# A change to a kernel

A Trainium2 kernel in raw Bass. Each change is traced through the code before it is run; then its result is given, and at the end why.

## The inputs

The reference program's inputs, by name, type and shape:

~~~text
x: float32 [128, 32, 128]
ctx_1024: float32 [128, 257, 128]
mask_BxS2_bk0: bool [128, 257]
mask_Bx1x1xS2_if1: int32 [128, 1, 1, 257]
L0_xattn_g1: float32 [128]
L0_xattn_b1: float32 [128]
L0_xattn_g2: float32 [128]
L0_xattn_b2: float32 [128]
L0_xattn_Wq: float32 [128, 1024]
L0_xattn_Wkv: float32 [128, 2048]
L0_xattn_Wout: float32 [1024, 128]
L0_attn_W_in: float32 [128, 128]
L0_attn_b_in: float32 [128]
L0_attn_W_gate: float32 [128, 128]
L0_attn_b_gate: float32 [128]
L0_attn_forget_lambda: float32 [128]
L0_ffn_w_gate: float32 [384, 128]
L0_ffn_w_up: float32 [384, 128]
L0_ffn_w_down: float32 [128, 384]
L1_xattn_W_q: float32 [128, 128]
L1_xattn_b_q: float32 [128]
L1_xattn_W_k: float32 [128, 128]
L1_xattn_b_k: float32 [128]
L1_xattn_W_v: float32 [128, 128]
L1_xattn_b_v: float32 [128]
L1_xattn_W_o: float32 [128, 128]
L1_xattn_b_o: float32 [128]
L1_attn_W_qkv: float32 [128, 384]
L1_attn_b_qkv: float32 [384]
L1_attn_W_proj: float32 [128, 128]
L1_attn_b_proj: float32 [128]
L1_ffn_gate_w: float32 [16, 128]
L1_ffn_w_gate_up: float32 [16, 128, 128]
L1_ffn_w_down: float32 [16, 64, 128]
L1_ffn_shared_w_gate: float32 [352, 128]
L1_ffn_shared_w_up: float32 [352, 128]
L1_ffn_shared_w_down: float32 [128, 352]
L1_ffn_shared_gate_w: float32 [1, 128]
~~~

## The kernel

This version passes the check below. Parts that the changes do not touch are left out, as marked.

~~~python
from contextlib import ExitStack
import numpy as np
import concourse.bass as bass
from concourse import mybir
F32 = mybir.dt.float32
BF16 = mybir.dt.bfloat16
F32R = mybir.dt.float32r
U8 = mybir.dt.uint8
I32 = mybir.dt.int32
ALU = mybir.AluOpType
ACT = mybir.ActivationFunctionType
AX = mybir.AxisListType
ds = bass.ds
P = 128
B, L, D = 128, 32, 128
N_CTX = 257
TOK = B * L
TILES = TOK // P
BPT = P // L
CH = 512
CHUNKS = TOK // CH
H = 16
DH0 = 64
DH1 = D // H
# ... lines 25 to 31 stand in the diff
NEG1 = 1e9
RNE = 12582912.0
QMAX = 32767.0
FF0 = 384
FB0 = FF0 // P
WBLK = 32
E_N, E_FF = 16, 64
PAIRS = E_N // 2
SH_FF = 352
SH_BLOCKS = [(0, 128), (128, 128), (256, 96)]
HI, LO = 0, 1
PASSES = ((LO, HI), (HI, LO), (HI, HI))
even = lambda n: n + n % 2
# ... lines 45 to 48 left out
def ln_stats(k, stack, name, extra=None):
    nc = k.nc
    n = TILES + (extra is not None)
    tile = lambda part: stack.enter_context(nc.sbuf_tensor(f"{name}_{part}", [P, n], F32))
    stats = k.stats[:, 0:n]
    mean, rstd, twice = tile("mean"), tile("rstd"), tile("twice")
    mean_sum, mean_diff, var, var_eps, inv, error, inner = (tile(part) for part in (
        "mean_sum", "mean_diff", "var", "var_eps", "inv", "error", "inner"))
    chain, inv_ready, root_ready = k.sem(f"{name}_chain"), k.sem(f"{name}_inv_ready"), k.sem(f"{name}_root_ready")
    with nc.Block() as block:
        @block.vector
        def _(dve):
# ... lines 61 to 63 left out
            first = int(extra is not None)
# ... lines 65 to 67 left out
            dve.wait_ge(chain, first + 3)
            nc.vector.tensor_scalar(mean[:], mean_sum[:], 0.5, None, ALU.mult).then_inc(chain, 1)
            nc.vector.scalar_tensor_tensor(mean_diff[:], mean_diff[:], 0.25, mean_diff[:], ALU.mult, ALU.mult).then_inc(chain, 1)
            dve.wait_ge(chain, first + 5)
            nc.vector.scalar_tensor_tensor(var[:], var[:], 1.0 / D, mean_diff[:], ALU.mult, ALU.add).then_inc(chain, 1)
            dve.wait_ge(chain, first + 6)
            def rsqrt(root, n, before):
                nc.vector.tensor_scalar(var_eps[:], var[:], EPS, None, ALU.add).then_inc(chain, 1)
                dve.wait_ge(chain, before + 1)
                nc.vector.reciprocal(inv[:], var_eps[:]).then_inc(inv_ready, 1)
# ... lines 78 to 85 left out
            if extra is not None:
                nc.vector.tensor_tensor(inner[:], rstd[:], rstd[:], ALU.mult).then_inc(chain, 1)
                dve.wait_ge(chain, first + 11)
                nc.vector.tensor_tensor(var[:], var[:], inner[:], ALU.mult).then_inc(chain, 1)
                dve.wait_ge(chain, first + 12)
                rsqrt(twice, 2, first + 12)
                nc.vector.tensor_tensor(twice[:], twice[:], rstd[:], ALU.mult).then_inc(chain, 1)
                dve.wait_ge(chain, first + 17)
# ... lines 94 to 99 left out
def layer_norm_T(k, name, yT):
    nc = k.nc
    with ExitStack() as stack:
# ... lines 103 to 105 left out
        z_ready, turned, copied = k.sem(f"{name}_z_ready"), k.sem(f"{name}_turned"), k.sem(f"{name}_copied")
        with nc.Block() as block:
            @block.vector
            def _(dve):
                with dve.Fori(0, CHUNKS // 4) as g:
                    for i in range(4):
# ... lines 112 to 117 left out
                        last.then_inc(z_ready, 1)
# ... lines 119 to 138 left out
def setup(k, io):
    nc = k.nc
    keep = k.keep
    sb = lambda name, shape, dt=F32: keep.enter_context(nc.sbuf_tensor(name, shape, dt))
    k.x = sb("x", [P, TILES * D])
    k.stats = sb("stats", [P, TILES + 1, 6])
    k.ident = sb("ident", [P, P])
# ... lines 146 to 166 left out
    ROWS = 12
# ... lines 168 to 171 left out
    k.A, k.U = (k.xattn0_weights.enter_context(nc.sbuf_tensor(n, [P, H, P], F32)) for n in ("A", "U"))
    with ExitStack() as stack:
        tb = lambda name, shape, dt=F32: stack.enter_context(nc.sbuf_tensor(name, shape, dt))
        rows = tb("rows", [ROWS, D])
# ... lines 176 to 190 left out
        turned, copied = k.sem("weights_turned"), k.sem("weights_copied")
        stats_ready = k.sem("x_stats_ready")
        rows_ready, mask_ready, mask_stored = k.sem("shared_gate_row"), k.sem("mask_ready"), k.sem("mask_stored")
        first = [(wkv0[:], io["L0_xattn_Wkv"]), (wq0[:], io["L0_xattn_Wq"]),
# ... lines 195 to 229 left out
        half = lambda t, h: t[DH0 * (h % 2):DH0 * (h % 2 + 1), h // 2, :]
        products = []
        for h in (0, 1, 8, 9):
            heads = range(h, h + 8, 2)
# ... lines 234 to 256 left out
        with nc.Block() as block:
# ... lines 258 to 285 left out
            def _(dve):
# ... lines 287 to 296 left out
                blocks = lambda a: a.rearrange("p j (n e) -> p (j n) e", e=WBLK)
# ... lines 298 to 347 left out
def wait(eng, sem, count):
    if not isinstance(count, int) or count > 0:
        eng.wait_ge(sem, count)
def wait_apart(k, eng, sem, count):
    eng.wait_ge(sem, count)
    eng.sem_inc(k.passed, 1)
# ... lines 354 to 361 left out
def live(g, j, ahead, n=B):
    return not isinstance(g, int) or 0 <= 8 * g + j + ahead < n
def xattn0_inputs(k, io, stack):
# ... lines 365 to 367 left out
    with ExitStack() as st:
        z2 = st.enter_context(nc.sbuf_tensor("lat_z2", [P, 2, 4, D], F32))
        lat = st.enter_context(nc.sbuf_tensor("lat_affine", [P, 2, 4, D], F32))
        tail = st.enter_context(nc.sbuf_tensor("ctx_tail_affine", [P, 2, D], F32))
        bank = [st.enter_context(nc.psum_tensor(f"lat_ps{u}", [P, CH], F32)) for u in range(2)]
        tail_ps = st.enter_context(nc.psum_tensor("lat_ps_tail", [P, P], F32))
        z2_ready, turned, copied = k.sem("lat_z2_ready"), k.sem("lat_turned"), k.sem("lat_copied")
        scaled, affine_ready, stored = k.sem("lat_scaled"), k.sem("lat_affine_ready"), [k.sem(f"lat_stored{u}") for u in range(2)]
        tail_z, tail_scaled, tail_turned, tail_stored = (k.sem(f"ctx_tail_{n}") for n in ("z", "scaled", "turned", "stored"))
# ... lines 377 to 379 left out
        with nc.Block() as block:
            @block.vector
            def _(dve):
                nc.vector.tensor_scalar(tail[:, 0, :], k.ctx_tail[:], mean[:, TILES:TILES + 1], rstd[:, TILES:TILES + 1],
                                        ALU.subtract, ALU.mult).then_inc(tail_z, 1)
                with dve.Fori(0, CHUNKS // 2) as g:
                    c = g * 2
                    for u in range(2):
# ... lines 388 to 395 left out
                        nc.vector.tensor_tensor(lat[:, u], z2[:, u], spread(k.g2), ALU.mult).then_inc(scaled, 1)
# ... lines 397 to 400 left out
            def _(pool):
                pool.wait_ge(tail_z, 1)
                nc.gpsimd.tensor_tensor(tail[:, 0, :], tail[:, 0, :], k.g1[:], ALU.mult).then_inc(tail_scaled, 1)
                pool.wait_ge(tail_scaled, 1)
                nc.gpsimd.tensor_tensor(tail[:, 1, :], tail[:, 0, :], k.b1[:], ALU.add).then_inc(tail_scaled, 1)
                with pool.Fori(0, CHUNKS // 2) as g:
                    c = g * 2
                    for u in range(2):
                        pool.wait_ge(scaled, c + (u + 1))
                        nc.gpsimd.tensor_tensor(lat[:, u], lat[:, u], spread(k.b2), ALU.add).then_inc(affine_ready, 1)
            @block.tensor
            def _(pe):
# ... lines 413 to 422 left out
                nc.tensor.transpose(tail_ps[:], tail[:, 1, :], k.ident[:]).then_inc(tail_turned, 1)
            @block.scalar
            def _(act):
                act.sem_inc(copied, 2)
                with act.Fori(0, CHUNKS // 2) as g:
                    c = g * 2
                    for u in range(2):
                        act.wait_ge(turned, c + (u + 3))
                        nc.scalar.activation(k.latT[:, ds((c + u) * CH, CH)], bank[u][:], ACT.Identity, bias=k.b2c,
                                             scale=k.g2c).then_inc(copied, 1)
                act.wait_ge(copied, CHUNKS + 2)
            @block.sync
            def _(sp):
                for u in range(2):
                    sp.sem_inc(stored[u], 16)
                with sp.Fori(0, CHUNKS // 2) as g:
                    c = g * 2
                    for u in range(2):
                        sp.wait_ge(affine_ready, c + (u + 1))
                        sp.dma_start(k.lat_dram[ds((c + u) * CH, CH), :].rearrange("(t p) d -> p t d", p=P),
                                     lat[:, u]).then_inc(stored[u], 16)
                sp.wait_ge(tail_scaled, 2)
                sp.dma_start(k.ctx_tail_dram, tail[:, 1, :]).then_inc(tail_stored, 16)
def xattn0(k, io):
    nc = k.nc
    with ExitStack() as stack:
        xattn0_inputs(k, io, stack)
        sb = lambda name, shape, dt=F32: stack.enter_context(nc.sbuf_tensor(name, shape, dt))
        psum = lambda name: stack.enter_context(nc.psum_tensor(name, [P, CH], F32))
        sem = k.sem
        raw = sb("a_raw", [P, 8, 2, D])
        stats, mv = sb("a_stats", [P, 2, 2, 6]), sb("a_mv", [P, 2, 2, 2])
        var, rstd = sb("a_var", [P, 2, 2]), sb("a_rstd", [P, 2, 2])
        z = sb("a_z", [P, 2, 2, D])
        xn = sb("a_xn", [P, 8, 2, D])
        tail = sb("a_tail", [P, 8, D])
        xnT = sb("a_xnT", [P, 2, 8, even(KEYS0)], F32R)
        kept = sb("a_kept", [P, 2, BPT, N_CTX], BF16)
        bias = sb("a_bias", [P, 8, KEYS0])
# ... lines 462 to 473 stand in the diff
        raw_loaded = [sem(f"a_raw_loaded{j}") for j in range(8)]
        kept_loaded = [sem(f"a_kept_loaded{u}") for u in range(2)]
        tail_loaded = [sem(f"a_tail_loaded{u}") for u in range(2)]
        stats_ready, mv_ready, var_ready, rstd_ready = sem("a_stats_ready"), sem("a_mv_ready"), sem("a_var_ready"), sem("a_rstd_ready")
        z_ready, scaled, xn_ready = sem("a_z_ready"), sem("a_scaled"), sem("a_xn_ready")
# ... lines 479 to 493 stand in the diff
        with nc.Block() as block:
            @block.sync
            def _(sp):
                def load_raw(g, j):
                    sp.dma_start(raw[:, j % 8], io["ctx_1024"][ds(g * 8 + j, 1), 0:2 * P, :].rearrange(
                        "b (t p) d -> p (b t) d", p=P)).then_inc(raw_loaded[j % 8], 16)
# ... lines 500 to 505 stand in the diff
                        wait(sp, z_ready, s + 1)
                        load_raw(g + 1, j)
# ... lines 508 to 522 stand in the diff
                    sp.wait_ge(stored, count)
                sp.wait_ge(zeroed, 1)
                run_steps(sp, step, LEAD)
# ... lines 526 to 549 stand in the diff
                        wait(pool, masked, s * 4 + 8 - 4)
                        lat = k.latT[:, ds((t + 2) * P, P)].rearrange("p (b l) -> p b l", l=L)
                        last = k.tailT[:, ds((t + 2) * BPT, BPT)].unsqueeze(2)
                        lat_half, last_half = ((lambda half, r=r: xnT[:, half, slots, r]) for r in (slice(2 * P, 2 * P + L), slice(KEYS0 - 1, KEYS0)))
                        nc.gpsimd.tensor_copy(lat_half(HI), lat)
                        nc.gpsimd.tensor_copy(last_half(HI), last).then_inc(keys_hi, 1)
                        wait_apart(k, pool, keys_hi, t + 3)
                        nc.gpsimd.tensor_tensor(lat_half(LO), lat, lat_half(HI), ALU.subtract)
                        nc.gpsimd.tensor_tensor(last_half(LO), last, last_half(HI), ALU.subtract)
                        wait_apart(k, pool, kept_loaded[u], (g + 2) * 16)
                        nc.gpsimd.tensor_scalar(bias[:, slots, 0:2 * P], kept[:, u, :, 0:2 * P], NEG0, -NEG0, ALU.mult, ALU.add)
                        nc.gpsimd.tensor_scalar(bias[:, slots, KEYS0 - 1:KEYS0], kept[:, u, :, 2 * P:N_CTX], NEG0, -NEG0,
                                                ALU.mult, ALU.add).then_inc(keys_ready, 1)
                run_steps(pool, step, LEAD)
# ... lines 564 to 628 stand in the diff
                        wait_apart(k, dve, x_added, t)
                        tile_stats(k, t - 1).then_inc(x_stats_ready, 1)
                dve.wait_ge(zeroed, 1)
                run_steps(dve, step, LEAD, LAG)
                dve.wait_ge(x_stats_ready, TILES)
# ... lines 634 to 676 stand in the diff
                            wait(act, proj_ready, t)
                        nc.scalar.activation(oT[:, :, b * L:(b + 1) * L].rearrange("p (f h) l -> p f h l", f=2),
                                             out_ps[:, :, 0:2 * P].rearrange("p f (h l) -> p f h l", l=L), ACT.Copy).then_inc(oT_ready, 1)
                run_steps(act, step, LEAD, LAG)
# ... lines 681 to 728 stand in the diff
                    t = tile_of(g, j)
                    wait(pe, q_copied, (t + ahead) * 4 + hg)
                    for h in range(4):
                        last = nc.tensor.matmul(q_ps[:, h * P:(h + 1) * P], k.A[:, 4 * hg + h, :],
                                                k.latT[:, ds((t + ahead) * P, P)], start=True, stop=True)
# ... lines 734 to 764 stand in the diff
                            last = nc.tensor.transpose(ctx_ps[:, kt * P:(kt + 1) * P], xn[:, n, kt, :], k.ident[:])
                        last.then_inc(ctx_turned, 1)
                    if here:
                        values(g, j, 1)
                        tail_values(g, j)
                run_steps(pe, step, LEAD, LAG)
    k.xattn0_weights.close()
def rglru0(k, io):
    nc = k.nc
    with ExitStack() as stack:
        sb = lambda name, shape: stack.enter_context(nc.sbuf_tensor(name, shape, F32))
        psum = lambda name: stack.enter_context(nc.psum_tensor(name, [P, CH], F32))
        sem = k.sem
# ... lines 778 to 780 left out
        ln_ps = [psum("r_ln0"), psum("r_ln1")]
        z_ready, ln_turned, ln_copied = sem("r_ln_z_ready"), sem("r_ln_turned"), sem("r_ln_copied")
# ... lines 783 to 786 left out
        in_ps, rec_ps = [psum("r_in0"), psum("r_in1")], [psum("r_rec0"), psum("r_rec1")]
        hT_ps = [psum("r_hT0"), psum("r_hT1")]
        gates_done, gates_read, chain = sem("r_gates_done"), sem("r_gates_read"), sem("r_softplus_chain")
        with nc.Block() as block:
            @block.tensor
            def _(pe):
# ... lines 793 to 798 left out
                for c in range(CHUNKS):
                    pe.wait_ge(z_ready, c + 1)
# ... lines 801 to 808 left out
            def _(act):
                def gates(c):
# ... lines 811 to 813 left out
                    nc.scalar.activation(alpha[:, cols], rec_ps[c % 2][:], ACT.Sigmoid, bias=k.b_gate).then_inc(gates_read, 1)
                act.wait_ge(chain, 1)
                nc.scalar.activation(sp_[:, 1:2], sp_[:, 0:1], ACT.Exp, scale=-1.0).then_inc(chain, 1)
                for c in range(CHUNKS):
                    act.wait_ge(ln_turned, c + 1)
                    nc.scalar.activation(yT[:, c * CH:(c + 1) * CH], ln_ps[c % 2][:], ACT.Copy).then_inc(ln_copied, 1)
# ... lines 820 to 824 left out
                nc.scalar.activation(alpha[:], alpha[:], ACT.Exp, scale=sp_[:, 5:6]).then_inc(gates_read, 1)
                act.wait_ge(gates_read, CHUNKS + 1)
            @block.vector
            def _(dve):
                size, e, q, q2, t, rate = (sp_[:, j:j + 1] for j in range(6))
                nc.vector.scalar_tensor_tensor(size, k.lam, -1.0, k.lam, ALU.mult, ALU.max).then_inc(chain, 1)
                for c in range(CHUNKS):
# ... lines 832 to 836 left out
                    last.then_inc(z_ready, 1)
# ... lines 838 to 840 left out
                nc.vector.reciprocal(q, q).then_inc(chain, 1)
# ... lines 842 to 856 left out
        squared, rooted, beta_ready, drive_ready, cleared, scanned, turned, added = (
            sem(f"r_{n}") for n in ("squared", "rooted", "beta_ready", "drive_ready", "cleared", "scanned", "turned", "added"))
# ... lines 859 to 930 left out
def tensor_scale(k, name, stack, maxima, factor=None):
# ... lines 932 to 934 left out
    chain, turned = k.sem(f"{name}_chain"), k.sem(f"{name}_turned")
    with ExitStack() as st:
        rows = st.enter_context(nc.sbuf_tensor(f"{name}_rows", [P, n, P], F32))
        rows_ps = st.enter_context(nc.psum_tensor(f"{name}_rows_ps", [P, CH], F32))
        with nc.Block() as block:
            @block.vector
            def _(dve):
# ... lines 942 to 947 left out
                scaled = 3
                if factor is not None:
                    nc.vector.tensor_scalar(q[:, 1], q[:, 1], factor, None, ALU.mult).then_inc(chain, 1)
                    scaled = 4
# ... lines 952 to 966 left out
def ffn0(k, io):
    nc = k.nc
    with ExitStack() as stack:
        sb = lambda name, shape: stack.enter_context(nc.sbuf_tensor(name, shape, F32))
        sem = k.sem
# ... lines 972 to 975 left out
        W = 2 * CH
        ITEMS = FB0 * TOK // W
        part = sb("f_part", [P, 3, W])
        gs_max, o_max = sb("f_gs_max", [P, 1, ITEMS]), sb("f_o_max", [P, 1, ITEMS])
        [(step, inv)] = tensor_scale(k, "f_y", stack, yT[:].unsqueeze(1))
        with ExitStack() as st:
# ... lines 982 to 985 left out
            scaled, y_ready, y_hi, y_lo, w_hi, w_lo = (sem(f"f_{n}") for n in ("y_scaled", "y_ready", "y_hi", "y_lo", "w_hi", "w_lo"))
# ... lines 987 to 990 left out
            with nc.Block() as block:
                @block.scalar
                def _(act):
                    def scale(c):
# ... lines 995 to 1163 left out
        down_ps, turn_ps = ([stack.enter_context(nc.psum_tensor(f"f_{n}{u}", [P, CH], F32)) for u in range(2)] for n in ("down", "turn"))
        x_stats_ready, o_scaled, o_quantised, down_done, down_copied, turned, added = (
            sem(f"f_{n}") for n in ("x_stats_ready", "o_scaled", "o_quantised", "down_done", "down_copied", "turned", "added"))
# ... lines 1167 to 1229 left out
def xattn1(k, io):
    nc = k.nc
    sem = k.sem
    with ExitStack() as stack:
        sb = lambda name, shape, dt=F32: stack.enter_context(nc.sbuf_tensor(name, shape, dt))
        q_all = sb("b_q", [P, TOK])
        tailT = sb("b_tailT", [P, B])
        with ExitStack() as st:
# ... lines 1238 to 1241 left out
            z_ready, ln_turned, ln_copied = sem("b_ln_z_ready"), sem("b_ln_turned"), sem("b_ln_copied")
            tail, v_tail = (st.enter_context(nc.sbuf_tensor(n, [B, D], F32)) for n in ("b_tail", "b_v_tail"))
            q_ps = [st.enter_context(nc.psum_tensor(f"b_q_ps{u}", [P, CH], F32)) for u in range(2)]
            tail_ps, v_ps = (st.enter_context(nc.psum_tensor(n, [P, P], F32)) for n in ("b_tail_ps", "b_v_tail_ps"))
# ... lines 1246 to 1304 left out
        bias = sb("b_bias", [P, 8, N_CTX])
# ... lines 1306 to 1309 left out
        neg = sb("b_neg", [P, 2, GROUPS, N_CTX])
        nmax = sb("b_nmax", [P, 2, GROUPS])
        prob = sb("b_prob", [P, 4, GROUPS, N_CTX])
        rsum, rinv = sb("b_rsum", [P, 4, GROUPS]), sb("b_rinv", [P, 4, GROUPS])
        probT = sb("b_probT", [P, 2, CH])
# ... lines 1315 to 1317 left out
        oT_sum, oT = sb("b_oT_sum", [P, P]), sb("b_oT", [P, P])
        psum = lambda name: stack.enter_context(nc.psum_tensor(name, [P, CH], F32))
        score_ps = [psum(f"b_score{g}") for g in range(GROUPS)]
        turn_ps = [psum("b_turn0"), psum("b_turn1")]
        out_ps, in_ps = psum("b_out"), psum("b_in")
        proj_ps = out_ps[:, P:2 * P]
        raw_loaded = [sem(f"b_raw_loaded{j}") for j in range(8)]
        kept_loaded, v_rows_loaded = ([sem(f"b_{n}_loaded{u}") for u in range(2)] for n in ("kept", "v_rows"))
        in_turned, in_copied, keys_ready, q_ready = sem("b_in_turned"), sem("b_in_copied"), sem("b_tile_keys_ready"), sem("b_q_ready")
        k_done, k_ready, v_done, v_ready = (sem(f"b_{n}") for n in ("k_done", "k_ready", "v_done", "v_ready"))
        scored, masked, exped, rinv_ready = (sem(f"b_{n}") for n in ("scored", "masked", "exped", "rinv_ready"))
        turned, probT_ready = [sem(f"b_turned{n}") for n in range(2)], [sem(f"b_probT_ready{n}") for n in range(2)]
        out_ready, weight_ready, last_ready, own_ready, sum_ready, oT_ready, proj_ready, x_added = (
            sem(f"b_{n}") for n in ("out_ready", "weight_ready", "last_ready", "own_ready", "sum_ready", "oT_ready",
                                    "proj_ready", "x_added"))
        x_stats_ready, biased = sem("b_x_stats_ready"), sem("b_biased")
        LEAD, LAG = 5, 2
        def tile_of(g, j, ahead=0):
            return g * 2 + (j + ahead) // 4
# ... lines 1337 to 1456 left out
                def exp(g, j, grp):
                    s, n, par = g * 8 + j, (j + 2) % 4, j % 2
                    act.wait_ge(masked, s * 4 + (9 + grp))
                    nc.scalar.activation(prob[:, n, grp, :], neg[:, par, grp, :], ACT.Exp, bias=nmax[:, par, grp:grp + 1],
                                         scale=-1.0, accum_out=rsum[:, n, grp:grp + 1]).then_inc(exped, 1)
# ... lines 1462 to 1490 left out
                def score(g, j):
                    s, n, tile = g * 8 + j, (j + 2) % 4, (j + 2) // 4 % 2
                    pe.wait_ge(k_ready, s + 3)
                    if n == 0:
                        pe.wait_ge(q_ready, tile_of(g, j, 2) + 1)
                    wait(pe, masked, s * 4 + 8)
                    for grp in range(GROUPS):
                        rows = slice(grp * 32, grp * 32 + 32)
                        last = nc.tensor.matmul(score_ps[grp][:, 0:N_CTX], qbd[rows, tile, n], kT[rows, n, :], start=True, stop=True)
                    last.then_inc(scored, 1)
                def turn(g, j, kt):
                    for grp in range(GROUPS):
                        last = nc.tensor.transpose(turn_ps[kt][:, grp * P:(grp + 1) * P],
                                                   prob[:, j % 4, grp, kt * P:(kt + 1) * P], k.ident[:])
                    last.then_inc(turned[kt], 1)
                def values(g, j, kt):
                    s = g * 8 + j
                    pe.wait_ge(probT_ready[kt], s + 1)
                    for grp in range(GROUPS):
                        rows = slice(grp * 32, grp * 32 + 32)
                        last = nc.tensor.matmul(out_ps[rows, 0:P], v[:, j, kt, rows], probT[:, kt, grp * P:(grp + 1) * P],
                                                start=False, stop=(kt == 1), skip_group_check=True)
                    return last
# ... lines 1514 to 1577 left out
    sem = k.sem
    POOL_HEADS = 12
    with ExitStack() as stack:
        sb = lambda name, shape, dt=F32: stack.enter_context(nc.sbuf_tensor(name, shape, dt))
        psum = lambda name: stack.enter_context(nc.psum_tensor(name, [P, CH], F32))
# ... lines 1583 to 1588 left out
        rmax, rsum, rinv = sb("s_rmax", [P, H]), sb("s_rsum", [P, H]), sb("s_rinv", [P, 2, H])
        probT, out, oT = sb("s_probT", [P, GROUPS, P]), sb("s_out", [P, 2, D]), sb("s_oT", [P, P])
        query_row, mask_row = sb("s_query_row", [L, P], BF16), sb("s_mask_row", [L, H, L], BF16)
        y_ps, qk_ps, v_ps, turn_ps, out_ps, proj_ps = (psum(f"s_{n}_ps") for n in ("y", "qk", "v", "turn", "out", "proj"))
        score_ps = [psum("s_score0"), psum("s_score1")]
        rows_ready, z_ready, y_turned, y_ready, qk_done, q_ready, keys_ready, spread_pool, spread_act, v_done, v_ready, biased = (
            sem(f"s_{n}") for n in ("rows_ready", "z_ready", "y_turned", "y_ready", "qk_done", "q_ready", "keys_ready", "spread_pool",
                                    "spread_act", "v_done", "v_ready", "biased"))
        scored, max_ready, shift_ready, exped, sum_ready, rinv_ready, turned, probT_ready = (
            sem(f"s_{n}") for n in ("scored", "max_ready", "shift_ready", "exped", "sum_ready", "rinv_ready", "turned", "probT_ready"))
        out_done, out_ready, out_turned, oT_ready, proj_done, x_added = (
            sem(f"s_{n}") for n in ("out_done", "out_ready", "out_turned", "oT_ready", "proj_done", "x_added"))
        x_stats_ready = sem("s_x_stats_ready")
        LEAD, LAG = 5, 2
# ... lines 1603 to 1763 left out
        last = nc.tensor.matmul(out, w(a), x(b), start=(start and n == 0), stop=(stop and n == len(PASSES) - 1))
# ... lines 1765 to 1767 left out
    sem = k.sem
    GRP = CH // P
    with ExitStack() as stack:
        sb = lambda name, shape, dt=F32: stack.enter_context(nc.sbuf_tensor(name, shape, dt))
        psum = lambda name: stack.enter_context(nc.psum_tensor(name, [P, CH], F32))
        logitT = sb("mr_logitT", [E_N, 2, CH])
        logits, rest, marked, first, second = (sb(f"mr_{n}", [P, TILES, E_N]) for n in ("logits", "rest", "marked", "first", "second"))
# ... lines 1775 to 1779 left out
        routed, copied, turned, gathered, y_hi, y_lo, loaded, w_hi, w_lo = (
            sem(f"mr_{n}") for n in ("routed", "copied", "turned", "gathered", "y_hi", "y_lo", "loaded", "w_hi", "w_lo"))
# ... lines 1782 to 1790 left out
                def turn(c, u):
                    pe.wait_ge(gathered, c + (u + 1))
                    wait_apart(k, pe, copied, c + (u + 3))
                    for j in range(GRP):
                        last = nc.tensor.transpose(token_ps[u][:, j * E_N:(j + 1) * E_N], logitT[:, u, j * P:(j + 1) * P],
                                                   k.ident[0:E_N, 0:E_N])
                    last.then_inc(turned, 1)
# ... lines 1798 to 1933 left out
    sem = k.sem
# ... lines 1935 to 1937 left out
        sb = lambda name, shape: stack.enter_context(nc.sbuf_tensor(name, shape, F32))
# ... lines 1939 to 1957 left out
        psum = lambda name: stack.enter_context(nc.psum_tensor(name, [P, CH], F32))
        act_in, mul_in = ([psum(f"m_{n}{u}") for u in range(2)] for n in ("g", "h"))
        gated_ps, expert_ps, shared_ps, turn_ps = (psum(f"m_{n}") for n in ("gated", "expert", "shared", "turn"))
# ... lines 1961 to 1968 left out
        experts_copied, shared_taken, total_ready, turned, x_added = (
            sem(f"m_{n}") for n in ("experts_copied", "shared_taken", "total_ready", "turned", "x_added"))
        rows = lambda j: P if j < PAIRS else SH_BLOCKS[j - PAIRS][1]
# ... lines 1972 to 2124 left out
    def sem(name):
        k.in_use.append(nc.alloc_semaphore(name=name))
        return k.in_use[-1]
    k.sem = sem
    k.keep0 = nc.dram_tensor("keep0", [B, N_CTX], BF16, kind="Internal").ap()
    k.keep1 = nc.dram_tensor("keep1", [B, N_CTX], BF16, kind="Internal").ap()
    k.lat_dram = nc.dram_tensor("latents_normalised", [TOK, D], F32, kind="Internal").ap()
    k.ctx_tail_dram = nc.dram_tensor("ctx_tail_normalised", [B, D], F32, kind="Internal").ap()
# ... lines 2133 to 2176 left out
def kernel(**inputs):
# ... lines 2178 to 2183 left out
    for name, a in {**inputs, **constants()}.items():
# ... lines 2185 to 2188 left out
        io[name] = nc.dram_tensor(f"in_{name}", a.shape, _mybir.dt.from_np(a.dtype), kind="ExternalInput").ap()
# ... lines 2190 to 2193 left out
~~~

## The check

Each version is built for the chip and then run in the instruction-level simulator with its race detector on. The run must end, and the outputs must be finite and agree with the reference within bounds. A version can fail by a data race, a semaphore race, a deadlock, NaN or inf, wrong values, a read of memory that it has not written, or a refusal by the build. The simulator fills memory that was never written with NaN and refuses most reads of bytes that still belong to an earlier tile.

## Change 1, to the kernel above

~~~diff
--- before.py
+++ after.py
@@ -25,7 +25,7 @@
 GROUPS = 4
 HG = H // GROUPS
 KEYS0 = N_CTX + L
-TAIL0 = L + 1
+N_BLOCKS = 2 * P // L
 HALF = P // 2
 EPS = 1e-5
 NEG0 = 3e38
@@ -462,12 +462,12 @@
         qT = sb("a_qT", [P, 2, 2, BPT, H, L], F32R)
         neg = sb("a_neg", [P, GROUPS, KEYS0])
         nmax = sb("a_nmax", [P, 2, GROUPS])
-        prob = sb("a_prob", [P, 2, GROUPS, KEYS0])
-        prob_tail = sb("a_prob_tail", [P, 2, 2, 2, HALF])
+        prob = sb("a_prob", [P, 2, GROUPS, (N_BLOCKS + 2) * L])
+        blocks, tail_blocks = sb("a_blocks", [P, 2, 4, 2, GROUPS, L]), sb("a_tail_blocks", [P, 2, 2, GROUPS, L])
+        probT, tail_probT = sb("a_probT", [P, 2, 4, 2, P]), sb("a_tail_probT", [P, 2, 2, P])
         rsum, rinv = sb("a_rsum", [P, 2, GROUPS]), sb("a_rinv", [P, 2, GROUPS])
-        probT = sb("a_probT", [P, 3, CH])
         oT = sb("a_oT", [P, H, P])
-        score_ps, turn_ps = [psum("a_score0"), psum("a_score1")], [psum("a_turn0"), psum("a_turn1")]
+        score_ps = [psum(f"a_score{grp}") for grp in range(GROUPS)]
         out_ps = stack.enter_context(nc.psum_tensor("a_out", [P, 2, CH], F32))
         ctx_ps, q_ps = psum("a_ctx"), psum("a_q")
         proj_ps = ctx_ps[:, 2 * P:2 * P + D]
@@ -479,15 +479,16 @@
         ctx_turned, xnT_hi, xnT_ready, keys_hi, keys_ready = (sem(f"a_{n}") for n in ("ctx_turned", "xnT_hi", "xnT_ready", "tile_keys_hi", "tile_keys_ready"))
         q_ready, q_hi, q_copied = sem("a_q_ready"), sem("a_q_hi"), sem("a_q_copied")
         scored, masked, exped, rinv_ready, prob_ready = (sem(f"a_{n}") for n in ("scored", "masked", "exped", "rinv_ready", "prob_ready"))
-        turned, probT_ready = [sem(f"a_turned{n}") for n in range(3)], [sem(f"a_probT_ready{n}") for n in range(3)]
+        blocks_ready = sem("a_blocks_ready")
+        probT_loaded, tail_probT_loaded = ([sem(f"a_{n}_loaded{u}") for u in range(2)] for n in ("probT", "tail_probT"))
         out_ready, oT_ready, proj_ready, x_added = (sem(f"a_{n}") for n in ("out_ready", "oT_ready", "proj_ready", "x_added"))
-        zeroed, tail_prob_ready = sem("a_zeroed"), sem("a_tail_prob_ready")
+        zeroed = sem("a_zeroed")
         x_stats_ready = sem("a_x_stats_ready")
-        LEAD, LAG = 5, 1
+        LEAD, LAG = 6, 1
         def tile_of(g, j, ahead=0):
             return g * 2 + (j + ahead) // 4
         def quarter(b):
-            return (1, b + 1) if b < 3 else (2, 0)
+            return (1, b + 2) if b < 2 else (2, b - 2)
         def q_half(g, j, half):
             ahead, hg = quarter(j % 4)
             return qT[:, half, (j // 4 + ahead) % 2, :, 4 * hg:4 * hg + 4, :].rearrange("p b h l -> p h b l")
@@ -500,6 +501,18 @@
                 def load_kept(t, u):
                     sp.dma_start(kept[:, u], k.keep0[ds(t * BPT, BPT), :].unsqueeze(0).broadcast_to([P, BPT, N_CTX]))\
                         .then_inc(kept_loaded[u], 16)
+                def spread_prob(g, j):
+                    s, n = g * 8 + j, (j + 1) % 2
+                    sp.wait_ge(blocks_ready, s + 2)
+                    wait(sp, out_ready, s)
+                    for i in range(4):
+                        heads = slice(i * L, (i + 1) * L)
+                        sp.dma_start(probT[:, n, i].rearrange("p t q -> p (t q)"),
+                                     blocks[heads, n].rearrange("c r t g l -> c r (t g l)")).then_inc(probT_loaded[n], 16)
+                    for i in range(4):
+                        heads, rows = slice(i * L, (i + 1) * L), slice(i // 2 * HALF, (i // 2 + 1) * HALF)
+                        sp.dma_start(tail_probT[rows, n, i % 2], tail_blocks[heads, n].rearrange("c r g l -> c r (g l)"))\
+                            .then_inc(tail_probT_loaded[n], 16)
                 def step(g, j):
                     s, t, u, b = g * 8 + j, tile_of(g, j), j // 4, j % 4
                     if live(g, j, 8):
@@ -508,15 +521,17 @@
                     if b == 0 and live(g, j, 8):
                         wait(sp, keys_ready, t + 1)
                         load_kept(t + 2, u)
+                    if live(g, j, 1):
+                        spread_prob(g, j)
                     if b == 3 and live(g, j, 8):
                         wait(sp, out_ready, s + 1)
                         rows = slice(4 * u, 4 * u + 4)
                         for first in (0, HALF):
-                            sp.dma_start(tail[first:first + L, rows, :], k.lat_dram[ds((t + 2) * P, P), :].rearrange(
+                            sp.dma_start(tail[first:first + 2 * L:2, rows, :], k.lat_dram[ds((t + 2) * P, P), :].rearrange(
                                 "(b l) d -> l b d", l=L)).then_inc(tail_loaded[u], 16)
-                            sp.dma_start(tail[first + L:first + L + 1, rows, :], k.ctx_tail_dram[ds((t + 2) * BPT, BPT), :].unsqueeze(0))\
+                            sp.dma_start(tail[first + 1:first + 2, rows, :], k.ctx_tail_dram[ds((t + 2) * BPT, BPT), :].unsqueeze(0))\
                                 .then_inc(tail_loaded[u], 16)
-                for j in range(3):
+                for j in range(8 - LEAD):
                     load_raw(0, j)
                 load_kept(0, 0)
                 for stored, count in k.latents_stored:
@@ -526,24 +541,24 @@
             @block.gpsimd
             def _(pool):
                 nc.gpsimd.memset(tail[:], 0.0)
-                nc.gpsimd.memset(prob_tail[:], 0.0)
+                nc.gpsimd.memset(prob[:, :, :, KEYS0:], 0.0)
                 for half in (HI, LO):
                     nc.gpsimd.tensor_copy(xnT[:, half, :, KEYS0:], k.zero[:].unsqueeze(1).broadcast_to([P, 8, even(KEYS0) - KEYS0]))
                 nc.gpsimd.memset(bias[:, :, 2 * P:2 * P + L], 0.0).then_inc(zeroed, 1)
                 spread = lambda a: a[:].unsqueeze(1).broadcast_to([P, 2, D])
                 def step(g, j):
                     s, t, u, b = g * 8 + j, tile_of(g, j), j // 4, j % 4
-                    if live(g, j, 4):
-                        n, par = (j + 4) % 8, j % 2
-                        pool.wait_ge(z_ready, s + 5)
+                    if live(g, j, 5):
+                        n, par = (j + 5) % 8, (j + 1) % 2
+                        pool.wait_ge(z_ready, s + 6)
                         nc.gpsimd.tensor_tensor(xn[:, n], z[:, par], spread(k.g1), ALU.mult).then_inc(scaled, 1)
-                        pool.wait_ge(scaled, s + 5)
+                        pool.wait_ge(scaled, s + 6)
                         nc.gpsimd.tensor_tensor(xn[:, n], xn[:, n], spread(k.b1), ALU.add).then_inc(xn_ready, 1)
-                    if live(g, j, 5):
-                        par = (j + 5) % 2
-                        wait_apart(k, pool, mv_ready, s + 6)
+                    if live(g, j, 6):
+                        par = j % 2
+                        wait_apart(k, pool, mv_ready, s + 7)
                         nc.gpsimd.tensor_scalar(var[:, par], mv[:, par, :, 1], EPS, None, ALU.add).then_inc(var_ready, 1)
-                        pool.wait_ge(var_ready, s + 6)
+                        pool.wait_ge(var_ready, s + 7)
                         nc.gpsimd.tensor_tensor(rstd[:, par], var[:, par], k.minus_half[:, 0:2], ALU.pow).then_inc(rstd_ready, 1)
                     if b == 3 and live(g, j, 8):
                         slots = slice(4 * u, 4 * u + 4)
@@ -564,65 +579,66 @@
             @block.vector
             def _(dve):
                 def mask(g, j, grp):
-                    s, n, par = g * 8 + j, (j + 1) % 8, (j + 1) % 2
+                    s, n, par = g * 8 + j, (j + 2) % 8, j % 2
                     if n % 4 == 0 and grp == 0:
-                        dve.wait_ge(keys_ready, tile_of(g, j, 1) + 1)
-                    wait_apart(k, dve, scored, s * 4 + (5 + grp))
+                        dve.wait_ge(keys_ready, tile_of(g, j, 2) + 1)
+                    wait_apart(k, dve, scored, s * 4 + (9 + grp))
                     nc.vector.tensor_tensor_reduce(
-                        out=neg[:, grp, :], in0=score_ps[grp % 2][:, 0:KEYS0], in1=bias[:, n, :], scale=-DH0 ** -0.5,
+                        out=neg[:, grp, :], in0=score_ps[grp][:, 0:KEYS0], in1=bias[:, n, :], scale=-DH0 ** -0.5,
                         scalar=3.4e38, op0=ALU.add, op1=ALU.min, accum_out=nmax[:, par, grp:grp + 1]).then_inc(masked, 1)
+                def turn_blocks(g, j):
+                    s, n = g * 8 + j, (j + 1) % 2
+                    dve.wait_ge(prob_ready, s + 2)
+                    for kt in range(2):
+                        nc.vector.transpose(blocks[:, n, :, kt].rearrange("p r g l -> p g r l"),
+                                            prob[:, n, :, kt * P:(kt + 1) * P].rearrange("p g (c r) -> p g r c", r=4))
+                    nc.vector.transpose(tail_blocks[:, n].rearrange("p r g l -> p g r l"),
+                                        prob[:, n, :, 2 * P:2 * P + 2 * L].rearrange("p g (r c) -> p g r c", r=2)).then_inc(blocks_ready, 1)
                 def step(g, j):
                     s, t, u, b = g * 8 + j, tile_of(g, j), j // 4, j % 4
-                    if live(g, j, 1):
+                    if live(g, j, 2):
                         mask(g, j, 0)
                         mask(g, j, 1)
-                    if live(g, j, 0):
-                        dve.wait_ge(turned[0], s + 1)
-                        nc.vector.tensor_copy(probT[:, 0, :], turn_ps[0][:]).then_inc(probT_ready[0], 1)
                     if live(g, j, 1):
+                        turn_blocks(g, j)
+                    if live(g, j, 2):
                         mask(g, j, 2)
                         mask(g, j, 3)
-                    if live(g, j, 5):
-                        n, par = (j + 5) % 8, (j + 5) % 2
-                        dve.wait_ge(raw_loaded[n], (g + (j + 5) // 8 + 1) * 16)
+                    if live(g, j, 6):
+                        n, par = (j + 6) % 8, j % 2
+                        dve.wait_ge(raw_loaded[n], (g + (j + 6) // 8 + 1) * 16)
                         for kt in range(2):
                             last = nc.vector.bn_stats(stats[:, par, kt, :], raw[:, n, kt, :])
                         last.then_inc(stats_ready, 1)
-                    if live(g, j, 4):
-                        n, par = (j + 4) % 8, j % 2
-                        dve.wait_ge(rstd_ready, s + 5)
-                        wait(dve, xn_ready, s + 3)
+                    if live(g, j, 5):
+                        n, par = (j + 5) % 8, (j + 1) % 2
+                        dve.wait_ge(rstd_ready, s + 6)
+                        wait(dve, xn_ready, s + 4)
                         for kt in range(2):
                             last = nc.vector.tensor_scalar(z[:, par, kt, :], raw[:, n, kt, :], mv[:, par, kt, 0:1],
                                                            rstd[:, par, kt:kt + 1], ALU.subtract, ALU.mult)
                         last.then_inc(z_ready, 1)
-                    if live(g, j, 5):
-                        par = (j + 5) % 2
-                        wait_apart(k, dve, stats_ready, s + 6)
+                    if live(g, j, 6):
+                        par = j % 2
+                        wait_apart(k, dve, stats_ready, s + 7)
                         for kt in range(2):
                             last = nc.vector.bn_aggr(mv[:, par, kt, :], stats[:, par, kt, :])
                         last.then_inc(mv_ready, 1)
-                    if live(g, j, 1):
-                        par = (j + 1) % 2
-                        dve.wait_ge(exped, s * 4 + 8)
-                        nc.vector.reciprocal(rinv[:, par, :], rsum[:, par, :]).then_inc(rinv_ready, 1)
-                        dve.wait_ge(rinv_ready, s + 2)
-                        nc.vector.tensor_tensor(
-                            prob_tail[:, par, :, :, 0:TAIL0].rearrange("p i f n -> p f i n"),
-                            prob[:, par, :, 2 * P:KEYS0].rearrange("p (f i) n -> p f i n", f=2),
-                            rinv[:, par, :].rearrange("p (f i) -> p f i", f=2).unsqueeze(3).broadcast_to([P, 2, 2, TAIL0]),
-                            ALU.mult).then_inc(tail_prob_ready, 1)
                     if live(g, j, 4 * quarter(b)[0] - b):
                         dve.wait_ge(q_hi, (t + quarter(b)[0]) * 4 + (quarter(b)[1] + 1))
                         nc.vector.tensor_tensor(q_half(g, j, LO), q_ps[:].rearrange("p (h b l) -> p h b l", h=4, l=L),
                                                 q_half(g, j, HI), ALU.subtract).then_inc(q_copied, 1)
+                    if live(g, j, 2):
+                        par = j % 2
+                        dve.wait_ge(exped, s * 4 + 12)
+                        nc.vector.reciprocal(rinv[:, par, :], rsum[:, par, :]).then_inc(rinv_ready, 1)
                     if b == 0 and live(g, j, -1):
                         dve.wait_ge(proj_ready, t)
                         xt = k.x[:, ds((t - 1) * D, D)]
                         nc.vector.tensor_tensor(xt, proj_ps, xt, ALU.add).then_inc(x_added, 1)
-                    if live(g, j, 3):
-                        dve.wait_ge(xnT_hi, s + 4)
-                        n = (j + 3) % 8
+                    if live(g, j, 4):
+                        dve.wait_ge(xnT_hi, s + 5)
+                        n = (j + 4) % 8
                         nc.vector.tensor_tensor(xnT[:, LO, n, 0:2 * P], ctx_ps[:, 0:2 * P], xnT[:, HI, n, 0:2 * P],
                                                 ALU.subtract).then_inc(xnT_ready, 1)
                     if b == 0 and live(g, j, -1):
@@ -634,43 +650,30 @@
             @block.scalar
             def _(act):
                 def exp(g, j, grp):
-                    s, par = g * 8 + j, (j + 1) % 2
-                    act.wait_ge(masked, s * 4 + (5 + grp))
-                    nc.scalar.activation(prob[:, par, grp, :], neg[:, grp, :], ACT.Exp, bias=nmax[:, par, grp:grp + 1],
+                    s, par = g * 8 + j, j % 2
+                    act.wait_ge(masked, s * 4 + (9 + grp))
+                    nc.scalar.activation(prob[:, par, grp, 0:KEYS0], neg[:, grp, :], ACT.Exp, bias=nmax[:, par, grp:grp + 1],
                                          scale=-1.0, accum_out=rsum[:, par, grp:grp + 1]).then_inc(exped, 1)
-                def normalise(g, j, grp):
-                    part = prob[:, (j + 1) % 2, grp, 0:2 * P]
-                    return nc.scalar.activation(part, part, ACT.Copy, scale=rinv[:, (j + 1) % 2, grp:grp + 1])
                 def step(g, j):
                     s, t, u, b = g * 8 + j, tile_of(g, j), j // 4, j % 4
-                    if live(g, j, 1):
-                        exp(g, j, 0)
-                        exp(g, j, 1)
-                    if live(g, j, 0):
-                        act.wait_ge(turned[1], s + 1)
-                        nc.scalar.activation(probT[:, 1, :], turn_ps[1][:], ACT.Copy).then_inc(probT_ready[1], 1)
-                    if live(g, j, 1):
-                        exp(g, j, 2)
-                        exp(g, j, 3)
+                    if live(g, j, 2):
+                        for grp in range(GROUPS):
+                            exp(g, j, grp)
                     ahead, hg = quarter(b)
                     if live(g, j, 4 * ahead - b):
                         act.wait_ge(q_ready, (t + ahead) * 4 + (hg + 1))
                         nc.scalar.activation(q_half(g, j, HI), q_ps[:].rearrange("p (h b l) -> p h b l", h=4, l=L),
                                              ACT.Copy).then_inc(q_hi, 1)
-                    if live(g, j, 1):
-                        act.wait_ge(rinv_ready, s + 2)
-                        act.wait_ge(exped, s * 4 + 8)
-                        normalise(g, j, 0)
-                        normalise(g, j, 1)
-                    if live(g, j, 0):
-                        act.wait_ge(turned[2], s + 1)
-                        nc.scalar.activation(probT[:, 2, 0:2 * P], turn_ps[0][:, 0:2 * P], ACT.Copy).then_inc(probT_ready[2], 1)
-                    if live(g, j, 1):
-                        normalise(g, j, 2)
-                        normalise(g, j, 3).then_inc(prob_ready, 1)
-                    if live(g, j, 3):
-                        act.wait_ge(ctx_turned, s + 4)
-                        nc.scalar.activation(xnT[:, HI, (j + 3) % 8, 0:2 * P], ctx_ps[:, 0:2 * P], ACT.Copy).then_inc(xnT_hi, 1)
+                    if live(g, j, 4):
+                        act.wait_ge(ctx_turned, s + 5)
+                        nc.scalar.activation(xnT[:, HI, (j + 4) % 8, 0:2 * P], ctx_ps[:, 0:2 * P], ACT.Copy).then_inc(xnT_hi, 1)
+                    if live(g, j, 2):
+                        act.wait_ge(rinv_ready, s + 3)
+                        act.wait_ge(exped, s * 4 + 12)
+                        for grp in range(GROUPS):
+                            part = prob[:, j % 2, grp, 0:KEYS0]
+                            last = nc.scalar.activation(part, part, ACT.Copy, scale=rinv[:, j % 2, grp:grp + 1])
+                        last.then_inc(prob_ready, 1)
                     if live(g, j, 0):
                         act.wait_ge(out_ready, s + 1)
                         if b == 0:
@@ -681,48 +684,33 @@
             @block.tensor
             def _(pe):
                 def score(g, j, grp):
-                    s, n, un, bn = g * 8 + j, (j + 1) % 8, (j + 1) // 4 % 2, (j + 1) % 4
+                    s, n, un, bn = g * 8 + j, (j + 2) % 8, (j + 2) // 4 % 2, (j + 2) % 4
                     if grp == 0:
-                        pe.wait_ge(xnT_ready, s + 2)
+                        pe.wait_ge(xnT_ready, s + 3)
                         if bn == 0:
-                            pe.wait_ge(keys_ready, tile_of(g, j, 1) + 1)
-                            pe.wait_ge(q_copied, tile_of(g, j, 1) * 4 + 4)
-                    wait(pe, masked, s * 4 + (3 + grp))
+                            pe.wait_ge(keys_ready, tile_of(g, j, 2) + 1)
+                            pe.wait_ge(q_copied, tile_of(g, j, 2) * 4 + 4)
+                    wait(pe, masked, s * 4 + (5 + grp))
                     for p, (a, c) in enumerate(PASSES):
-                        last = nc.tensor.matmul(score_ps[grp % 2][:, 0:even(KEYS0)], qT[:, a, un, bn, 4 * grp:4 * grp + 4, :],
+                        last = nc.tensor.matmul(score_ps[grp][:, 0:even(KEYS0)], qT[:, a, un, bn, 4 * grp:4 * grp + 4, :],
                                                 xnT[:, c, n, :], start=(p == 0), stop=(p == len(PASSES) - 1))
                     last.then_inc(scored, 1)
-                def turn(g, j, kt):
-                    s = g * 8 + j
+                def values(g, j, kt):
+                    s, u = g * 8 + j, j % 2
                     if kt == 0:
-                        pe.wait_ge(prob_ready, s + 1)
-                        wait(pe, probT_ready[2], s)
-                    for grp in range(GROUPS):
-                        last = nc.tensor.transpose(turn_ps[kt][:, grp * P:(grp + 1) * P],
-                                                   prob[:, j % 2, grp, kt * P:(kt + 1) * P], k.ident[:])
-                    last.then_inc(turned[kt], 1)
-                def turn_tails(g, j):
-                    pe.wait_ge(tail_prob_ready, g * 8 + j + 1)
-                    wait_apart(k, pe, probT_ready[0], g * 8 + j + 1)
-                    for i in range(2):
-                        last = nc.tensor.transpose(turn_ps[0][:, i * P:(i + 1) * P], prob_tail[:, j % 2, i].rearrange("p f n -> p (f n)"), k.ident[:])
-                    last.then_inc(turned[2], 1)
-                def values(g, j, kt):
-                    s = g * 8 + j
-                    pe.wait_ge(probT_ready[kt], s + 1)
-                    if kt == 0:
+                        pe.wait_ge(probT_loaded[u], (g * 4 + (j // 2 + 1)) * 64)
                         wait(pe, oT_ready, s)
                     for half in range(2):
-                        nc.tensor.matmul(out_ps[:, half, 0:2 * P], xn[:, j, kt, :], probT[:, kt, half * 2 * P:(half + 1) * 2 * P],
+                        nc.tensor.matmul(out_ps[:, half, 0:2 * P], xn[:, j, kt, :], probT[:, u, 2 * half:2 * half + 2, kt, :],
                                          start=(kt == 0), stop=False)
                 def tail_values(g, j):
-                    s = g * 8 + j
-                    pe.wait_ge(probT_ready[2], s + 1)
+                    s, u = g * 8 + j, j % 2
+                    pe.wait_ge(tail_probT_loaded[u], (g * 4 + (j // 2 + 1)) * 64)
                     if j % 4 == 0:
                         pe.wait_ge(tail_loaded[j // 4], (g + 1) * 64)
                     for half in range(2):
                         rows = slice(half * HALF, (half + 1) * HALF)
-                        last = nc.tensor.matmul(out_ps[:, half, 0:2 * P], tail[rows, j, :], probT[rows, 2, 0:2 * P], start=False, stop=True)
+                        last = nc.tensor.matmul(out_ps[:, half, 0:2 * P], tail[rows, j, :], tail_probT[rows, u], start=False, stop=True)
                     last.then_inc(out_ready, 1)
                 def query(g, j):
                     ahead, hg = quarter(j % 4)
@@ -734,31 +722,25 @@
                     last.then_inc(q_ready, 1)
                 def step(g, j):
                     s, t, u, b = g * 8 + j, tile_of(g, j), j // 4, j % 4
-                    here, ahead = live(g, j, 0), live(g, j, 1)
-                    if ahead:
-                        score(g, j, 0)
-                        score(g, j, 1)
-                    if here:
-                        turn(g, j, 0)
-                        turn(g, j, 1)
-                    if ahead:
-                        score(g, j, 2)
-                        score(g, j, 3)
+                    here = live(g, j, 0)
+                    if live(g, j, 2):
+                        for grp in range(GROUPS):
+                            score(g, j, grp)
                     if live(g, j, 4 * quarter(b)[0] - b):
                         query(g, j)
                     if b == 0 and live(g, j, -1):
                         pe.wait_ge(oT_ready, s)
-                        wait(pe, xnT_ready, s + 3 if live(g, j, 2) else B)
-                        for h in range(H):
-                            last = nc.tensor.matmul(proj_ps, oT[:, h, :], k.U[:, h, :], start=(h == 0), stop=(h == H - 1))
+                        wait(pe, xnT_ready, s + 4 if live(g, j, 3) else B)
+                        for slot in range(H):
+                            last = nc.tensor.matmul(proj_ps, oT[:, slot, :], k.U[:, slot % GROUPS * HG + slot // GROUPS, :],
+                                                    start=(slot == 0), stop=(slot == H - 1))
                         last.then_inc(proj_ready, 1)
                     if here:
                         values(g, j, 0)
-                        turn_tails(g, j)
-                    if live(g, j, 3):
-                        n = (j + 3) % 8
-                        pe.wait_ge(xn_ready, s + 4)
-                        wait(pe, xnT_ready, s + 3)
+                    if live(g, j, 4):
+                        n = (j + 4) % 8
+                        pe.wait_ge(xn_ready, s + 5)
+                        wait(pe, xnT_ready, s + 4)
                         if b == 0:
                             wait(pe, x_added, t)
                         for kt in range(2):
~~~

### Trace

1. Hunks in order.
 - Constants: `TAIL0` goes and `N_BLOCKS` = 8 arrives.
 - Buffers: `prob` widens from 289 to 320 columns. `blocks`, `tail_blocks`, two-slot `probT` and `tail_probT` arrive; `prob_tail` goes. `score_ps` becomes four banks and `turn_ps` goes.
 - Semaphores: `blocks_ready`, `probT_loaded[2]` and `tail_probT_loaded[2]` replace `turned` and `probT_ready`. `LEAD` becomes 6 and `quarter` shifts.
 - SP: `spread_prob`; tail rows interleaved.
 - Pool: zeroes `prob` columns from 289; look-ahead 5/6.
 - DVE: `mask` runs two rows ahead, `turn_blocks` is new, statistics move up one row.
 - ACT: four exps, normalise over all 289 columns, no PSUM turns.
 - PE: scores two rows ahead, PE transposes of `prob` removed, head order of `k.U` permuted.

2. Space. PSUM is 4 + 2 + 1 + 1 = 8 banks, as before (2 + 2 + 2 + 1 + 1). SBUF grows by 992 - 2048 - 6144 + 8192 + 2048 + 8192 + 2048 = 13280 bytes per partition. Setup allocations are left out, so no total can be formed.

3. Does the new layout deliver the right key to the right partition? `"p g (c r) -> p g r c", r=4` makes key = 4c + r. After the 32x32 turn, `blocks[32i+c, n, r, kt, g, l]` holds key kt*128+4c+r of head 4g+i. The DMA flattens (c, r) into partition 4c+r of `probT[:, n, i]`, the order of `xn[:, j, kt, :]`. Both SBUF sides step partitions only in dim 0, which the DMA page of the Trainium skill requires. The layout agrees.

4. Tail: key 256+32r+c goes to row 2c+r of its half. Latents are r = 0, loaded at `tail[first:first + 2 * L:2, ...]`; the context tail is row `first + 1`. Rows with r = 1, c > 0 take columns 289..319, which Pool zeroes before `zeroed`, and DVE waits `zeroed`. `i // 2` selects the half and `i % 2` the column group, matching `tail_values`. No unwritten byte is read.

5. Heads: output slot is 4i+g and the head is 4g+i. `slot % GROUPS * HG + slot // GROUPS` gives 4g+i. Correct.

6. Query counts: at step s the count is s+7. The first step, s = -6 (g = -1, j = 2), gives tile 0, quarter 0, count 1. Row 0 is scored at s = -2 and needs `q_copied` 4, produced at s = -3. A `qT` slot is rewritten from step 4(T-2)+2, while tile T-2's last score is at step 4(T-2)+1, earlier on PE than the `q_ready` that ACT awaits. `load_raw` for 0 and 1, then step -6 loading row 2, is gapless.

7. Statistics: z of row s+5 uses parity (j+1)%2 and waits `xn_ready` s+4, which is row s+3, the old owner. Pool's `xn` slot for row s+5 overwrites row s-3. Is row s-3 finished with? `z_ready` follows `mask(g, j, 3)`, hence `scored` for row s+2, which PE issues after `values` of row s-1. The TensorE page says matmuls complete in program order, so that slot is free. The z condition (s+5 < 128) is stricter than the mask condition, so the end keeps the chain too.

8. Score banks: PE waits `masked` s*4+5+grp, row s+1 of the same group, before rewriting that bank. `neg` is free because the preceding step's reciprocal waited `exped` s*4+8. `prob` for row s+2 is written after `masked` for that row, which DVE issues after `turn_blocks` of row s. The `rinv` overwrite is covered by the `prob_ready` wait in that same `turn_blocks`.

9. `probT` slot for row s+1: SP waits `blocks_ready` s+2 and `out_ready` s, so row s-1's readers are done. Four DMAs of 16 give 64, and PE waits (g*4 + j//2 + 1)*64, full totals only. The next use of that semaphore is issued after PE consumed the previous one, so no counts mix.

10. Cycles? Values of row s need blocks of row s (DVE step s-1), which need `prob_ready` from ACT step s-2, which needs `rinv` from DVE step s-2. SP's `out_ready` s+1 wait at b = 3 follows its spread of row s+1. `ctx` turns at PE step s need `xn` from Pool step s-1. Every dependence points to an earlier step or an earlier place within the step, so no deadlock.

11. Who protects `blocks[:, n]` against being rewritten while the SP DMAs of row s-1 still read it? `turn_blocks` for row s+1 waits only `dve.wait_ge(prob_ready, s + 2)`. Neither `probT_loaded` nor `tail_probT_loaded` is awaited by DVE.
 Middle trip, s = 40: blocks slot 1 (row 41) was used by row 39. Before it, `mask(g, j, 0)` waited `scored` for row 42. PE issued that score after `values` and `tail_values` of row 39, which waited the loads of row 39. The chain closes there, through the mask.

12. Last trips. The mask runs under `live(g, j, 2)` while the turn runs under `live(g, j, 1)`. At s = 125 the mask covers row 127, PE has passed row 124, and slot 0 (row 126 over row 124) is safe. At s = 126 (g = 15, j = 6) row 128 does not exist, so no mask runs, and `turn_blocks` writes row 127 into slot 1 over row 125.
 Which wait implies that the DMAs of row 125 landed? `prob_ready` 128 comes from ACT step 125, where the normalise of row 127 precedes `act.wait_ge(out_ready, s + 1)` for row 125. ACT has therefore only seen `out_ready` 125, meaning row 124. DVE's last `scored` wait was row 127, issued by PE at step 125 before `values` of row 125. Rows 125's loads are awaited only inside those values.

13. Can another DVE wait in steps 125 and 126 supply it? Statistics, z and the xnT copies are past their live ranges, the query is finished, and `proj_ready` needs b = 0. The reciprocal of row 127 waits `exped`, again ahead of row 125's values. SP issued row 125's reads after `blocks_ready` 126, but issue is not completion: the Trainium skill's DMA page says only the full completion semaphore shows it, and DVE never inherits that. The same holds for `tail_blocks`.
 `run_steps` is left out, but the `live` limits apply to an integer g, as the end requires.

14. The first fault supported by the printed lines is the missing order at the last row: DVE writes `blocks[:, 1]` and `tail_blocks[:, 1]` for row 127 with nothing ordering it after the SP reads of row 125. In elapsed time the DMAs may usually be done, so values could still agree; a detector that judges order would report it. Layout, counts and banks otherwise close. Whether the builder accepts the [128, 256] against [32, 4, 256] DMA shapes is not shown. The forecast is a data race.

Verdict before the run: it fails with a data race (chance of passing: 35 in 100).

### Result

The version failed with a data race.

~~~text
RaceCondition: Single-core race (core 0)
WRITE(a_blocks) without proper synchronization with prior op READ(a_blocks) that updates a_probT_loaded1 to 3984, but this WRITE only waited on a_probT_loaded1 >= 3968. The prior op is SDMA packets on HWDGE queue of SP (qSPDynamicHW) engines 0,1,2,3,4,5,6,7,8,9,10,11,12,13,14,15 (#1333 on engine 0).
Prior Instruction I-1183 :  SP DMACopy wait:S[a_out_ready]>=124 out=[dt.float32@a_probT_set+1024:[[2048, 128], [1, 1], [1, 256]]] in=[dt.float32@a_blocks_set+1024:[[2048, 32], [256, 4], [1, 256]]] queue=qSPDynamicHW mode=Copy oob_is_err=True cce_op=AluOpType.bypass single_packet=False ant_dge_precooked=False  update:S[a_probT_loaded1]+=16
Current Instruction I-2573 : DVE StreamTranspose wait:S[a_prob_ready]>=128 out=[dt.float32@a_blocks_set+1024:[[2048, 128], [32, 4], [256, 4], [1, 32]]] in=[dt.float32@a_prob_set+1280:[[2560, 128], [320, 4], [1, 4], [4, 32]]] 
~~~

## Trying a fix

Steps 12 and 13 found it. I-1183, SP's first `probT` DMA for row 125, takes `a_probT_loaded1` from 62 * 64 = 3968 to 3984. I-2573 is the DVE turn of row 127, waiting `prob_ready` 128. DVE must await 63 * 64 = 4032 there, and the tail semaphore likewise.

~~~diff
--- before.py
+++ after.py
@@ -589,4 +589,6 @@
                 def turn_blocks(g, j):
                     s, n = g * 8 + j, (j + 1) % 2
+                    wait(dve, probT_loaded[n], (g * 4 + (j + 1) // 2) * 64)
+                    wait(dve, tail_probT_loaded[n], (g * 4 + (j + 1) // 2) * 64)
                     dve.wait_ge(prob_ready, s + 2)
                     for kt in range(2):
~~~

Row s+1 has (s+1)//2 earlier rows in its slot, so the waits ask for exactly their loads: 0 for rows 0 and 1, 4032 for row 127. The next increments follow `blocks_ready`, after these waits, so no count mixes. SP issues row s-1's loads at its step s-2, needing only PE step s-3, so no cycle appears. The remaining risk is a second hidden fault, in left-out code or in the values; a pass is likelier than not. Chance of passing: 80 in 100.

The patched version passed the check.

The pass confirms that the two waits cure the fault; the patched version was not run on a chip. They name the loads of the slot's earlier rows. They give up only the overlap of row 127's turn with row 125's reads, since the mask already ordered earlier turns. No run tested the tail wait alone. "needing only PE step s-3" is false: SP also waits `blocks_ready` s, from DVE step s-2, still without a cycle.

## Why change 1 failed

A slot that DMAs read may be rewritten by a compute engine only after something that implies their full completion has reached the writer, directly or through another engine. The rule comes from the DMA page of the Trainium skill: only the full completion count shows that a transfer is done, so a chip could be harmed. How often timing would hide it is not run.

Before the change no DMA read a DVE buffer here: PE turned `prob` into PSUM, and its wait on `probT_ready[2]` ordered the reuse of the banks from one row to the next.

The trace in hindsight. Step 12 decided it, with step 13 ruling out the other DVE waits at the end. Step 11 had shown that the mask closes the chain in the main loop.

The message also settles step 14's doubt about the DMA shapes: the instruction was built with [128, 1, 256] against [32, 4, 256]. Step 13's claim about `tail_blocks` follows from the same printed waits, though the message names only `a_blocks`; the patched version orders that buffer through its own semaphore. Step 13 rested in part on `run_steps`, which is left out.

To carry over. Where a buffer's reuse is protected only through another row's wait, compare the `live` limits of the two and run the last trips. If the protecting block stops a row earlier, the writer needs another wait, direct or through another engine, that implies the full completion of the DMAs that read the buffer.
